# A change to a kernel

A Trainium2 kernel in raw Bass. Each change is traced through the code before it is run; then its result is given, and at the end why.

## The inputs

The reference program's inputs, by name, type and shape:

~~~text
x: float32 [3125, 128]
src: int32 [100000]
dst: int32 [100000]
edge_type_4: int32 [100000]
edge_weight: float32 [100000]
L0_gnn_W1w: float32 [128, 128]
L0_gnn_W1b: float32 [128]
L0_gnn_U1w: float32 [128, 128]
L0_gnn_U1b: float32 [128]
L0_gnn_W2w: float32 [128, 128]
L0_gnn_W2b: float32 [128]
L0_gnn_U2w: float32 [128, 128]
L0_gnn_U2b: float32 [128]
L0_gnn_W3w: float32 [128, 128]
L0_gnn_W3b: float32 [128]
L0_gnn_U3w: float32 [128, 128]
L0_gnn_U3b: float32 [128]
L0_gnn_bn_g: float32 [128]
L0_gnn_bn_b: float32 [128]
L0_gnn_m_w0: float32 [128, 128]
L0_gnn_m_b0: float32 [128]
L0_gnn_m_bng: float32 [128]
L0_gnn_m_bnb: float32 [128]
L0_gnn_m_w1: float32 [128, 128]
L0_gnn_m_b1: float32 [128]
L1_gnn_W: float32 [4, 128, 128]
L1_gnn_attn_src: float32 [4, 4, 32]
L1_gnn_attn_dst: float32 [4, 4, 32]
L1_gnn_bias: float32 [128]
L1_gnn_ln_gamma: float32 [128]
L1_gnn_ln_beta: float32 [128]
L2_gnn_q_w: float32 [128, 128]
L2_gnn_q_b: float32 [128]
L2_gnn_k_w: float32 [128, 128]
L2_gnn_v_w: float32 [128, 128]
L2_gnn_out_w: float32 [128, 128]
L2_gnn_out_b: float32 [128]
L2_gnn_g1: float32 [128]
L2_gnn_b1: float32 [128]
L2_gnn_lin1_w: float32 [512, 128]
L2_gnn_lin1_b: float32 [512]
L2_gnn_lin2_w: float32 [128, 512]
L2_gnn_lin2_b: float32 [128]
L2_gnn_g2: float32 [128]
L2_gnn_b2: float32 [128]
L3_gnn_Wm: float32 [257, 128]
L3_gnn_bm: float32 [128]
L3_gnn_W1: float32 [256, 128]
L3_gnn_b1: float32 [128]
L3_gnn_W2: float32 [128, 128]
L3_gnn_b2: float32 [128]
~~~

## The kernel

This version passes the check below. Parts that the changes do not touch are left out, as marked.

~~~python
from contextlib import ExitStack, contextmanager
import concourse.bass as bass
from concourse import mybir
F32 = mybir.dt.float32
BF16 = mybir.dt.bfloat16
I32 = mybir.dt.int32
ALU = mybir.AluOpType
ACT = mybir.ActivationFunctionType
AX = mybir.AxisListType
P = 128
N, D, E = 3125, 128, 100000
NB = -(-N // P)
NP = NB * P
TAIL = N - (NB - 1) * P
HALF = 14
BODY = 2 * HALF
TURNS = 28
T = BODY * TURNS
EP = P * T
LAST = E - (P - 1) * T
assert EP >= E and 0 < LAST <= T
RING = 4
# ... lines 23 to 30 stand in the diff
FF = 4
# ... lines 32 to 37 stand in the diff
REALCH = [(c, min(512, N - c)) for c in range(0, N, 512)]
TRANSPOSED = ["L0_gnn_W1w", "L0_gnn_U1w", "L0_gnn_W2w", "L0_gnn_U2w", "L0_gnn_W3w", "L0_gnn_U3w",
# ... lines 40 to 50 left out
def spread(ap, axis, shape):
    return ap.unsqueeze(axis).broadcast_to(shape)
def hold(eng, sem, value):
    eng.wait_ge(sem, value)
    eng.nop(nofuse=True)
# ... lines 56 to 58 left out
    def sem(name):
        sems.append(nc.alloc_semaphore(f"{of}_{name}"))
        return sems[-1]
# ... lines 62 to 66 left out
def allocate(nc, ctx):
    m = Memory()
    def sb(name, shape, dt=F32):
        return ctx.enter_context(nc.sbuf_tensor(name, shape, dt))
    def dram(name, shape, dt=F32):
        return nc.dram_tensor(name, shape, dt, kind="Internal").ap()
    m.src = sb("src", [P, T + AHEAD], I32)
    m.src_rel = sb("src_rel", [P, T + AHEAD], I32)
# ... lines 75 to 87 left out
    m.ident = sb("ident", [P, P])
    m.spare = sb("spare", [P, 1])
    m.lower = sb("lower", [P, P])
    m.tri = sb("tri", [P, P])
    m.ones = sb("ones", [P, P])
    m.eps = sb("eps", [P, 1])
    m.wt = sb("wt", [P, SLOTS, P])
    m.cols = sb("cols", [P, len(COLUMNS)])
    m.lin1_b = sb("lin1_b", [P, FF])
    m.rows = sb("rows", [P, len(ROWS), D])
    m.w_rel = sb("w_rel", [P, REL, D])
# ... lines 99 to 106 stand in the diff
    m.rows1 = dram("rows1", [EP + 1 + P, R1])
    m.rows2 = dram("rows2", [EP + 1 + P, R2])
    m.rows3 = dram("rows3", [EP + 1 + P, D])
    m.table1 = dram("table1", [NP * REL, HS])
    m.dst1 = dram("dst1", [NP, RH])
    m.query2 = dram("query2", [NP, D])
    m.table2 = dram("table2", [NP, 2 * D])
    m.table3 = dram("table3", [NP, D])
    return m
class Arena:
    def __init__(self, m):
        self.m, self.at = m, 0
    def __call__(self, *shape, dt=F32):
        n = 1
        for s in shape:
            n *= s
# ... lines 123 to 129 stand in the diff
            ap = ap.rearrange("p (a b) -> p a b", b=shape[1])
        if len(shape) == 3:
            ap = ap.rearrange("p (a b c) -> p a b c", b=shape[1], c=shape[2])
        return ap
def setup_phase(nc, m, I):
    with phase(nc, "setup_phase") as sem:
        A = Arena(m)
        dst = A(T, dt=I32)
        typ = A(T, dt=I32)
        dstf = A(T)
        typf = A(T)
        lo_i = A(T, dt=I32)
        hi_i = A(T, dt=I32)
        lo = A(T, dt=BF16)
        hi = A(T, dt=BF16)
        same = A(T)
        prev_last = A(1, dt=I32)
        prev_lastf = A(1)
        iota = A(P, dt=BF16)
        iota_i = A(P, dt=I32)
# ... lines 150 to 155 left out
        deg, tot, incl, end1, tmp, ones_nb = (A(NB) for _ in range(6))
        count, firstf, whole = A(1), A(1), A(1)
# ... lines 158 to 163 stand in the diff
        l_w, l_small = sem("weights_loaded"), sem("small_loaded")
        zeroed, tabs_zeroed = sem("scratch_zeroed"), sem("tables_zeroed")
        prep = sem("edge_parts")
        hot_free = [sem(f"hot_free{h}") for h in range(2)]
        hot_made = [sem(f"hot_made{h}") for h in range(2)]
        deg_done, cum_done, whole_done = sem("degrees_counted"), sem("degrees_summed"), sem("whole_spread")
# ... lines 170 to 175 stand in the diff
        with nc.Block() as block:
            @block.gpsimd
            def _(eng):
                eng.memset(zeros, 0.0).then_inc(const, 1)
                eng.iota(iota_i, [[1, P]], base=0, channel_multiplier=0).then_inc(const, 1)
                eng.memset(nul, 0.0).then_inc(const, 1)
                eng.memset(m.ones[:, :], 1.0).then_inc(const, 1)
                eng.wait_ge(const, 4)
                eng.affine_select(out=m.ident[:, :], in_=m.ones[:, :], compare_op=ALU.is_equal, fill=0.0, base=0,
# ... lines 185 to 187 left out
                eng.affine_select(out=m.tri[:, :], in_=m.ones[:, :], compare_op=ALU.is_ge, fill=0.0, base=0,
                                  pattern=[[1, P]], channel_multiplier=-1).then_inc(const, 1)
                eng.iota(spare_start, [[P, NB]], base=EP, channel_multiplier=1,
                         allow_small_or_imprecise_dtypes=True).then_inc(const, 1)
                eng.iota(m.spare[:, :], [[1, 1]], base=NP, channel_multiplier=1,
                         allow_small_or_imprecise_dtypes=True).then_inc(const, 1)
                eng.iota(spare_row, [[1, 1]], base=EP + 1, channel_multiplier=1,
                         allow_small_or_imprecise_dtypes=True).then_inc(const, 1)
                eng.iota(lane_base, [[1, 1]], base=-1, channel_multiplier=T,
                         allow_small_or_imprecise_dtypes=True).then_inc(const, 1)
# ... lines 198 to 205 stand in the diff
                for b in range(NB):
                    eng.indirect_dma_start(out=m.seg_rows[:, :],
                                           out_offset=bass.IndirectOffsetOnAxis(ap=m.start[:, b:b + 1], axis=0),
                                           in_=m.xN[:, b, :], in_offset=None).then_inc(scattered, 16)
                eng.wait_ge(scattered, 16 * NB)
# ... lines 211 to 217 stand in the diff
                    eng.dma_start(tile[127:128, 0:LAST], I[name][127 * T:E].rearrange("(p t) -> p t", p=1)).then_inc(s, 16)
                eng.dma_start(prev_last[1:P, :], I["dst"][0:(P - 1) * T].rearrange("(p t) -> p t", t=T)[:, T - 1:T],
# ... lines 220 to 231 stand in the diff
                    eng.dma_start(w_nat[:, s, :], I[name]).then_inc(l_w, 16)
                eng.dma_start(w_nat[:, LIN1:LIN2, :], I["L2_gnn_lin1_w"].rearrange("(j o) i -> o j i", o=P)).then_inc(l_w, 16)
                eng.dma_start(w_nat[:, LIN2:SLOTS, :], I["L2_gnn_lin2_w"].rearrange("o (j i) -> o j i", i=P)).then_inc(l_w, 16)
                eng.wait_ge(const, 1)
                eng.wait_ge(l_dst, 48)
                with eng.Fori(0, TURNS) as i:
                    eng.dma_start(lanes(m.seg_rows)[:, bass.ds(i * BODY, BODY), :].rearrange("p t f -> p (t f)"), zeros).then_inc(zeroed, 16)
                for c, name in enumerate(COLUMNS):
                    eng.dma_start(m.cols[:, c:c + 1], I[name].rearrange("(p a) -> p a", a=1), allow_slow_non_contiguous=True).then_inc(l_small, 16)
                eng.dma_start(m.lin1_b[:, :], I["L2_gnn_lin1_b"].rearrange("(j p) -> p j", p=P), allow_slow_non_contiguous=True).then_inc(l_small, 16)
                for r, name in enumerate(ROWS):
                    eng.dma_start(m.rows[:, r, :], I[name].partition_broadcast(P)).then_inc(l_small, 16)
                eng.dma_start(m.w_rel[:, :, :], I["L1_gnn_W"].rearrange("r i o -> i r o")).then_inc(l_small, 16)
# ... lines 245 to 250 stand in the diff
                for k, (c, w) in enumerate(CHUNKS):
                    eng.wait_ge(xt_done, k + 1)
                    eng.activation(m.xT[:, c:c + w], ps[:, k % 2, 0:w], ACT.Copy).then_inc(xt_kept, 1)
                eng.wait_ge(l_small, 16 * SMALL)
                eng.wait_ge(zeroed, 16 * ZEROS)
                for j in range(TABS):
                    eng.dma_start(m.tabs[j][0:NP, :].rearrange("(p r) f -> p (r f)", p=P), zeros[:, 0:NB * D]).then_inc(tabs_zeroed, 16)
# ... lines 258 to 264 stand in the diff
                with eng.Fori(0, TURNS) as i:
                    for h in range(2):
                        eng.wait_ge(hot_made[h], 2 * i + 2)
                        for j in range(HALF):
                            t = eng.matmul(ps[:, 7, 0:NB], hot_lo[h][:, j, :], hot_hi[h][:, j, :], start=False, stop=False,
                                           skip_group_check=True)
# ... lines 271 to 273 left out
                eng.matmul(ps[:, 6, 0:NB], m.tri[:, :], deg, start=True, stop=True)
# ... lines 275 to 280 stand in the diff
                        t = eng.transpose(ps[:, g, k * P:k * P + P], w_nat[:, 4 * g + k, :], m.ident[:, :])
                    t.then_inc(wt_done, 1)
                eng.wait_ge(l_x, 32)
                for k, (c, w) in enumerate(CHUNKS):
# ... lines 285 to 287 left out
                    for b in range(w // P):
                        t = eng.transpose(ps[:, k % 2, b * P:b * P + P], m.xN[:, c // P + b, :], m.ident[:, :])
                    t.then_inc(xt_done, 1)
            @block.vector
            def _(eng):
                eng.memset(dst[96:P, LAST:T], NP - 1).then_inc(fixed, 1)
                eng.memset(m.src[:, LAST:T + AHEAD], 0).then_inc(fixed, 1)
                eng.memset(typ[96:P, LAST:T], 0).then_inc(fixed, 1)
                eng.memset(m.val[96:P, LAST:T], 0.0).then_inc(fixed, 1)
                eng.memset(prev_last, -1).then_inc(fixed, 1)
                eng.memset(m.xN[:, NB - 1, :], 0.0).then_inc(fixed, 1)
                eng.wait_ge(l_dst, 48)
                eng.tensor_copy(dstf, dst).then_inc(prep, 1)
                eng.tensor_scalar(lo_i, dst, P - 1, None, ALU.bitwise_and).then_inc(prep, 1)
                eng.tensor_scalar(hi_i, dst, 7, None, ALU.logical_shift_right).then_inc(prep, 1)
                eng.wait_ge(prep, S_LOI)
# ... lines 304 to 310 stand in the diff
                    for h in range(2):
                        eng.wait_ge(hot_free[h], i + 1)
                        eng.tensor_tensor(hot_lo[h], spread(iota, 1, [P, HALF, P]),
                                          spread(lo[:, bass.ds(i * BODY + h * HALF, HALF)], 2, [P, HALF, P]), ALU.is_equal).then_inc(hot_made[h], 1)
                        eng.tensor_tensor(hot_hi[h], spread(iota[:, 0:NB], 1, [P, HALF, NB]),
                                          spread(hi[:, bass.ds(i * BODY + h * HALF, HALF)], 2, [P, HALF, NB]), ALU.is_equal).then_inc(hot_made[h], 1)
                n = S_PREV
                def step(ins):
                    nonlocal n
                    n += 1
                    ins.then_inc(prep, 1)
                    eng.wait_ge(prep, n)
                    return n
# ... lines 324 to 341 left out
                step(eng.tensor_tensor(m.keep[:, 0:1], dstf[:, 0:1], prev_lastf, ALU.is_equal))
                step(eng.memset(m.keep[:, T:T + BODY], 0.0))
                step(eng.tensor_scalar(m.reset[:, :], m.keep[:, :], -1.0, BIG, ALU.add, ALU.mult))
                step(eng.tensor_scalar(same, dstf, dstf[:, 0:1], None, ALU.is_equal))
                step(eng.tensor_reduce(count, same, AX.X, ALU.add))
                step(eng.tensor_tensor(firstf, count, lane_base, ALU.add))
                step(eng.tensor_copy(m.first_end[:, :], firstf))
                step(eng.tensor_tensor(firstf, firstf, spare_row, ALU.subtract))
# ... lines 350 to 420 stand in the diff
                eng.wait_ge(cleared, 1)
                for k in range(RH // 4):
                    eng.dma_start(m.seg_dst[0:EP, :].rearrange("(p t) f -> p (t f)", p=P)[:, k * T * 4:(k + 1) * T * 4],
                                  zeros[:, 0:T * 4]).then_inc(dst_cleared, 16)
                eng.wait_ge(dst_cleared, 16 * (RH // 4))
            @block.gpsimd
            def _(eng):
                eng.indirect_dma_start(out=xr[1][:, HALF - 1, :], out_offset=None, in_=I["x"],
                                       in_offset=bass.IndirectOffsetOnAxis(ap=m.lane_first[:, 0:1], axis=0)).then_inc(first, 16)
                eng.wait_ge(cleared, 1)
# ... lines 431 to 531 stand in the diff
        self.eng, self.sem, self.n = eng, sem, start
    def put(self, ins):
        ins.then_inc(self.sem, 1)
        self.n += 1
    def wait(self):
        self.eng.wait_ge(self.sem, self.n)
    def then(self, ins):
        self.put(ins)
        self.wait()
# ... lines 541 to 543 left out
    for step in range(len(CHUNKS) + len(stages) - 1):
# ... lines 545 to 547 left out
def layer0_nodes(nc, m, I):
    with phase(nc, "layer0_nodes") as sem:
        A = Arena(m)
        big = A(8 * NP)
        agg = [big[:, j * NP:(j + 1) * NP].rearrange("p (b f) -> p b f", f=D) for j in range(TABS)]
        aggT, uT, rT, oT = (big[:, j * NP:(j + 1) * NP] for j in range(4, 8))
        fT, hT, gT, h2T = (big[:, j * NP:(j + 1) * NP] for j in (1, 2, 3, 1))
        y = agg[0]
        bias = A(3)
        st_b = A(len(REALCH), 6)
        mv_b = A(2)
        sd_b, scale, shift = A(1), A(1), A(1)
# ... lines 560 to 563 left out
        fold = A(REL * D)
        w_att = A(2 * RH)
        ed = A(NB, RH)
        tab = [A(REL, HS) for _ in range(TAB_TILES)]
        ps = m.psum
        wt, col = m.wt, m.cols
        def c(name):
            k = COLUMNS.index(name)
# ... lines 572 to 577 stand in the diff
        agg_made = sem("agg_made")
        agg_t, agg_k = sem("agg_turned"), sem("agg_kept")
        u_sum, u_made = sem("u_summed"), sem("u_made")
        r_sum, r_made, rx_made = sem("r_summed"), sem("r_made"), sem("rx_made")
        f_sum, f_made, o_made = sem("f_summed"), sem("f_made"), sem("o_made")
# ... lines 583 to 596 left out
        with nc.Block() as block:
# ... lines 598 to 614 left out
            def _(eng):
                for b in range(NB):
                    eng.wait_ge(ed_made, b + 1)
                    eng.indirect_dma_start(out=m.seg_dst, out_offset=bass.IndirectOffsetOnAxis(ap=m.start[:, b:b + 1], axis=0),
                                           in_=ed[:, b, :], in_offset=None).then_inc(scattered, 16)
                eng.wait_ge(scattered, 16 * NB)
            @block.tensor
# ... lines 622 to 648 stand in the diff
                eng.wait_ge(agg_k, NCH)
                for k, (at, n) in enumerate(CHUNKS):
# ... lines 651 to 654 left out
                eng.wait_ge(u_made, NCH)
# ... lines 656 to 679 left out
                eng.wait_ge(r_made, NCH)
                eng.wait_ge(f_made, NCH)
# ... lines 682 to 684 left out
            def _(eng):
# ... lines 686 to 703 stand in the diff
                for k, (at, n) in enumerate(CHUNKS):
                    eng.activation(hT[:, at:at + n], oT[:, at:at + n], ACT.Relu, bias=shift, scale=scale).then_inc(h_made, 1)
                for k, (at, n) in enumerate(CHUNKS):
                    eng.wait_ge(g_sum, k + 1)
                    eng.activation(gT[:, at:at + n], ps[:, k % 2, 0:n], ACT.Identity, bias=c("L0_gnn_m_b0")).then_inc(g_made, 1)
                eng.wait_ge(var2, 1)
                eng.activation(sd_b, mv_b[:, 1:2], ACT.Sqrt, bias=m.eps[:, 0:1]).then_inc(root2, 1)
# ... lines 711 to 729 left out
            def _(eng):
                v = Steps(eng, vec)
                for k, (a, b) in enumerate((("W1b", "U1b"), ("W2b", "U2b"), ("W3b", "U3b"))):
                    v.put(eng.tensor_tensor(bias[:, k:k + 1], c("L0_gnn_" + a), c("L0_gnn_" + b), ALU.add))
                eng.wait_ge(attn_in, 32)
                for k in range(2):
                    v.then(eng.tensor_tensor(fold, m.w_rel[:, :, :].rearrange("p r f -> p (r f)"), attn[:, k, :], ALU.mult))
                    v.then(eng.tensor_reduce(w_att[:, k * RH:(k + 1) * RH], fold.rearrange("p (a d) -> p a d", d=D1), AX.X, ALU.add))
                eng.engine_nop().then_inc(att_made, 1)
                v.then(eng.tensor_tensor(m.xN[:, :, :], m.xN[:, :, :], spread(m.rows[:, ROWS.index("L0_gnn_m_b1"), :], 1, [P, NB, D]), ALU.add))
# ... lines 740 to 747 stand in the diff
                    eng.tensor_tensor(rT[:, at:at + n], rT[:, at:at + n], m.xT[:, at:at + n], ALU.mult).then_inc(rx_made, 1)
                def moments(made, x, k):
                    at, n = REALCH[k]
# ... lines 751 to 804 left out
        self.before = before
# ... lines 806 to 808 left out
COLS = HALF + 1
# ... lines 810 to 819 left out
    return eng.scalar_tensor_tensor(out=gap, in0=top, scalar=FLOOR, in1=e, op0=ALU.max, op1=ALU.subtract)
# ... lines 821 to 826 left out
def layer1_edges(nc, m, I):
    with phase(nc, "layer1_edges") as sem:
        A = Arena(m)
        states = A(2 * HALF * R1)
        rows = [states[:, h * HALF * R1:(h + 1) * HALF * R1].rearrange("p (t f) -> p t f", f=R1) for h in range(2)]
# ... lines 832 to 841 left out
        sums = [A(RH, COLS) for _ in range(2)]
# ... lines 843 to 848 left out
        hot = [A(HALF, REL) for _ in range(2)]
        idx = [A(HALF, dt=I32) for _ in range(RING)]
# ... lines 851 to 854 left out
        scored, weighed, summed = sem("score_steps"), sem("weight_steps"), sem("sum_steps")
        exped, hot_made, masked, filled = sem("exponentials"), sem("relations_staged"), sem("features_apart"), sem("state_columns_filled")
        marks, kept = sem("resets_staged"), sem("keeps_staged")
        staged = [sem(f"indices_staged{k}") for k in range(RING)]
# ... lines 859 to 874 left out
        with nc.Block() as block:
# ... lines 876 to 887 left out
            def _(eng):
                eng.indirect_dma_start(out=ed_first, out_offset=None, in_=m.dst1,
                                       in_offset=bass.IndirectOffsetOnAxis(ap=m.lane_first[:, 0:1], axis=0)).then_inc(ed_first_in, 16)
                with eng.Fori(0, LOOPS) as i:
                    for k in range(RING):
# ... lines 893 to 895 left out
                        for j in range(HALF):
                            eng.indirect_dma_start(out=feat[k][:, j, :], out_offset=None, in_=m.table1,
                                                   in_offset=bass.IndirectOffsetOnAxis(ap=idx[k][:, j:j + 1], axis=0)).then_inc(landed[k], 16)
# ... lines 899 to 1046 left out
        A = Arena(m)
        W, C, H, DH = chunks * P, chunks, heads, P // heads
        R = W + 2 * C * H
# ... lines 1050 to 1052 left out
        add = [A(2, P) for _ in range(C)]
# ... lines 1054 to 1057 left out
        ps = m.psum
        row_in, fixed = sem("first_rows_landed"), sem("first_rows_fixed")
# ... lines 1060 to 1151 left out
        A = Arena(m)
# ... lines 1153 to 1162 left out
        ps = m.psum
# ... lines 1164 to 1315 left out
        A = Arena(m)
        kv = [A(HALF, 2 * D) for _ in range(RING)]
        q = [A(HALF, D) for _ in range(RING)]
        rows = [A(HALF, R2) for _ in range(2)]
# ... lines 1320 to 1328 left out
        idx = [A(HALF, dt=I32) for _ in range(RING)]
# ... lines 1330 to 1332 left out
        carried = sem("queries_carried")
        scored, summed = sem("score_steps"), sem("sum_steps")
        exped, filled = sem("exponentials"), sem("state_columns_filled")
        marks, kept = sem("resets_staged"), sem("keeps_staged")
        staged = [sem(f"indices_staged{k}") for k in range(RING)]
# ... lines 1338 to 1477 left out
        A = Arena(m)
# ... lines 1479 to 1491 left out
        sd_b, scale, shift = A(1), A(1), A(1)
# ... lines 1493 to 1495 left out
        ps = m.psum
# ... lines 1497 to 1730 left out
        A = Arena(m)
        feat = [A(HALF, D) for _ in range(2)]
        rows = [A(HALF, D) for _ in range(2)]
        resets, vals = A(BODY), A(BODY)
        idx = [A(HALF, dt=I32) for _ in range(2)]
        begun = sem("states_begun")
        steps = sem("edge_steps")
        staged = [sem(f"indices_staged{h}") for h in range(2)]
# ... lines 1739 to 1802 left out
        A = Arena(m)
# ... lines 1804 to 1806 left out
        agg = A(NB, D)
# ... lines 1808 to 1812 left out
        ps = m.psum
# ... lines 1814 to 1816 left out
        row_in, fixed = sem("first_rows_landed"), sem("first_rows_fixed")
# ... lines 1818 to 1967 left out
    arrays, I, outs = {}, {}, []
# ... lines 1969 to 1971 left out
        I[name] = nc.dram_tensor(f"in_{name}_dram", a.shape, _mybir.dt.from_np(a.dtype), kind="ExternalInput").ap()
# ... lines 1973 to 1979 left out
~~~

## The check

Each version is built for the chip and then run in the instruction-level simulator with its race detector on. The run must end, and the outputs must be finite and agree with the reference within bounds. A version can fail by a data race, a semaphore race, a deadlock, NaN or inf, wrong values, a read of memory that it has not written, or a refusal by the build. The simulator fills memory that was never written with NaN and refuses most reads of bytes that still belong to an earlier tile. The race detector takes semaphore waits and drains, with what follows from them, as order. Queue order serves between TensorE's matmuls and transposes, except in the row-tile case below; on another engine it does not order a compute instruction's write after an earlier compute instruction's read, whatever the distance. It also counts as data races, when nothing orders them, two engines on one PSUM bank and 32-partition quadrant, reads included; two matmuls from different row tiles of one tiling mode into one bank and quadrant; and two Pool instructions in which different Q7 cores both read or both write the same 16 partitions, the cores being counted from each operand's start partition. A wait on an engine's compute instruction covers its earlier compute instructions. Most reads of SBUF or PSUM bytes last written under another tensor's name are refused, padding included.

## Change 1, to the kernel above

~~~diff
--- before.py
+++ after.py
@@ -23,8 +23,15 @@
 LOOPS = T // (RING * HALF)
 AHEAD = RING * HALF
 assert T == LOOPS * RING * HALF
-SEVEN = 7
-TABS = 4
+GROUP = 3
+GROUPS = 6
+PER_HALF = GROUPS // 2
+POOLED = GROUP * GROUPS
+PLACED = BODY - POOLED
+HOTS = 5
+TABS = 3
+SLOT = 132
+assert PLACED % HOTS == 0 and POOLED % TABS == 0 and GROUP == TABS
 REL, H1, D1 = 4, 4, 32
 RH = REL * H1
 H2, D2 = 8, 16
@@ -32,6 +39,7 @@
 R1 = REL * D + 2 * RH
 R2 = D + 2 * H2
 HS = D + H1
+ARENA = 35040
 BIG = 1e30
 EPS = 1e-5
 CHUNKS = [(c, min(512, NP - c)) for c in range(0, NP, 512)]
@@ -99,8 +107,12 @@
     m.w3 = sb("w3", [P, 5, D])
     m.edge_w = sb("edge_w", [P, D])
     m.lane_end = sb("lane_end", [P, R1])
-    m.arena = sb("arena", [P, 35040])
+    m.order_w = sb("order_w", [P, 1])
+    m.order_top = sb("order_top", [P, 1])
+    m.arena = sb("arena", [P, ARENA])
     m.psum = ctx.enter_context(nc.psum_tensor("psum", [P, 8, 512], F32))
+    m.node_ids = m.arena[:, ARENA - N:ARENA]
+    m.src_lanes = dram("src_lanes", [T + 1, P])
     m.seg_rows = dram("seg_rows", [EP + NP, D])
     m.seg_dst = dram("seg_dst", [EP + NP, RH])
     m.tabs = [dram(f"tab{j}", [NP + P, D]) for j in range(TABS)]
@@ -123,7 +135,7 @@
         words = n if dt != BF16 else -(-n // 2)
         ap = self.m.arena[:, self.at:self.at + words]
         self.at += words
-        assert self.at <= 35040, self.at
+        assert self.at <= ARENA, self.at
         if dt != F32:
             ap = ap.bitcast(dt)
         if len(shape) == 2:
@@ -158,6 +170,9 @@
         zeros = A(BODY * D)
         neutral = A(R1 + D)
         w_nat = A(SLOTS, P)
+        srcf = A(T)
+        turned_src = A(T // SRCB, P)
+        order_i = A(2, dt=I32)
         fixed = sem("fixed_parts_set")
         const = sem("constants_made")
         l_dst, l_edge, l_x, l_prev = sem("dst_loaded"), sem("edges_loaded"), sem("x_loaded"), sem("prev_loaded")
@@ -170,6 +185,8 @@
         wt_done, wt_kept = sem("weights_turned"), sem("weights_kept")
         xt_done, xt_kept = sem("x_turned"), sem("x_kept")
         scattered = sem("x_scattered")
+        l_src, srcf_made = sem("src_loaded"), sem("src_as_float")
+        src_done, src_kept, src_stored = sem("src_turned"), sem("src_kept"), sem("src_stored")
         ps = m.psum
         WGROUPS = SLOTS // 4
         (S_DSTF, S_LOI, S_HII, S_LO, S_HI, S_PREV) = range(1, 7)
@@ -198,8 +215,12 @@
                 eng.memset(m.eps[:, :], EPS).then_inc(const, 1)
                 eng.memset(ones_nb, 1.0).then_inc(const, 1)
                 eng.memset(neutral[:, 0:R1], 0.0).then_inc(const, 1)
-                eng.wait_ge(const, 14)
+                eng.iota(order_i[:, 0:1], [[1, 1]], base=127 + 63, channel_multiplier=-1).then_inc(const, 1)
+                eng.iota(order_i[:, 1:2], [[1, 1]], base=127 - 63, channel_multiplier=1).then_inc(const, 1)
+                eng.wait_ge(const, 16)
                 eng.memset(neutral[:, R1 - RH:R1 + D], -BIG).then_inc(const, 1)
+                eng.iota(m.node_ids, [[1, N]], base=0, channel_multiplier=0,
+                         allow_small_or_imprecise_dtypes=True)
                 eng.wait_ge(l_x, 32)
                 eng.wait_ge(zeroed, 16 * ZEROS)
                 eng.wait_ge(prep, S_START)
@@ -211,7 +232,7 @@
             @block.sync
             def _(eng):
                 eng.wait_ge(fixed, 6)
-                for tile, name, s in ((dst, "dst", l_dst), (m.src[:, 0:T], "src", l_edge),
+                for tile, name, s in ((dst, "dst", l_dst), (m.src[:, 0:T], "src", l_src),
                                       (typ, "edge_type_4", l_edge), (m.val[:, :], "edge_weight", l_edge)):
                     eng.dma_start(tile[0:112, :], I[name][0:112 * T].rearrange("(p t) -> p t", t=T)).then_inc(s, 16)
                     eng.dma_start(tile[112:127, :], I[name][112 * T:127 * T].rearrange("(p t) -> p t", t=T)).then_inc(s, 16)
@@ -220,12 +241,15 @@
                               allow_slow_non_contiguous=True).then_inc(l_prev, 16)
                 eng.dma_start(m.xN[:, 0:NB - 1, :], I["x"][0:(NB - 1) * P, :].rearrange("(b p) f -> p b f", p=P)).then_inc(l_x, 16)
                 eng.dma_start(m.xN[0:TAIL, NB - 1, :], I["x"][(NB - 1) * P:N, :]).then_inc(l_x, 16)
-                eng.wait_ge(const, 15)
+                eng.wait_ge(const, 17)
                 eng.dma_start(m.rows1[EP:EP + 1, :], neutral[0:1, 0:R1]).then_inc(zeroed, 16)
                 eng.dma_start(m.rows2[EP:EP + 1, :], neutral[0:1, R1 - RH - D - H2:R1 - RH + H2]).then_inc(zeroed, 16)
                 eng.dma_start(m.rows3[EP:EP + 1, :], neutral[0:1, R1:R1 + D]).then_inc(zeroed, 16)
                 for rows, width in ((m.rows1, R1), (m.rows2, R2), (m.rows3, D)):
                     eng.dma_start(rows[EP + 1:EP + 1 + P, :], zeros[:, 0:width]).then_inc(zeroed, 16)
+                eng.wait_ge(src_kept, 2)
+                eng.dma_start(m.src_lanes[0:T, :].rearrange("(b p) l -> p b l", p=SRCB), turned_src[0:SRCB]).then_inc(src_stored, 16)
+                eng.wait_ge(src_stored, 16)
             @block.scalar
             def _(eng):
                 for s, name in enumerate(TRANSPOSED):
@@ -245,6 +269,13 @@
                 for k, (name, at) in enumerate((("L3_gnn_Wm", 0), ("L3_gnn_Wm", D), ("L3_gnn_W1", 0), ("L3_gnn_W1", D), ("L3_gnn_W2", 0))):
                     eng.dma_start(m.w3[:, k, :], I[name][at:at + D, :]).then_inc(l_small, 16)
                 eng.dma_start(m.edge_w[:, :], I["L3_gnn_Wm"][2 * D, :].partition_broadcast(P)).then_inc(l_small, 16)
+                eng.wait_ge(l_src, 48)
+                eng.wait_ge(fixed, 6)
+                eng.activation(srcf, m.src[:, 0:T], ACT.Copy).then_inc(srcf_made, 1)
+                eng.wait_ge(src_done, 1)
+                for k, n in enumerate((4, T // SRCB - 4)):
+                    eng.activation(turned_src[0:SRCB, 4 * k:4 * k + n, :], ps[0:SRCB, 3 + k, 0:n * P].rearrange("p (a b) -> p a b", b=P),
+                                   ACT.Copy).then_inc(src_kept, 1)
                 for g in range(WGROUPS):
                     eng.wait_ge(wt_done, g + 1)
                     eng.activation(m.wt[:, 4 * g:4 * g + 4, :], ps[:, g, :].rearrange("p (a b) -> p a b", b=P), ACT.Copy).then_inc(wt_kept, 1)
@@ -258,7 +289,7 @@
                 eng.wait_ge(tabs_zeroed, 16 * TABS)
             @block.tensor
             def _(eng):
-                eng.wait_ge(const, 15)
+                eng.wait_ge(const, 17)
                 eng.matmul(ps[:, 7, 0:NB], nul, nul[:, 0:NB], start=True, stop=False)
                 for h in range(2):
                     eng.nop().then_inc(hot_free[h], 1)
@@ -275,6 +306,11 @@
                 eng.matmul(ps[:, 6, 64:64 + NB], m.ones[:, :], deg, start=True, stop=True).then_inc(cum_done, 1)
                 eng.wait_ge(prep, S_WHOLE)
                 eng.matmul(ps[:, 5, 0:P], whole.broadcast_to([P, P]), m.ident[:, :], start=True, stop=True).then_inc(whole_done, 1)
+                eng.wait_ge(srcf_made, 1)
+                for b in range(T // SRCB):
+                    t = eng.transpose(ps[0:SRCB, 3 + b // 4, (b % 4) * P:(b % 4) * P + P], srcf[:, b * SRCB:(b + 1) * SRCB], m.ident[:, :])
+                t.then_inc(src_done, 1)
+                eng.wait_ge(src_kept, 2)
                 eng.wait_ge(l_w, 16 * (len(TRANSPOSED) + 2))
                 for g in range(WGROUPS):
                     for k in range(4):
@@ -304,7 +340,9 @@
                 eng.tensor_copy(lo, lo_i).then_inc(prep, 1)
                 eng.wait_ge(prep, S_HII)
                 eng.tensor_copy(hi, hi_i).then_inc(prep, 1)
-                eng.wait_ge(const, 15)
+                eng.wait_ge(const, 17)
+                eng.tensor_scalar(m.order_w[:, :].bitcast(I32), order_i[:, 0:1], 23, None, ALU.logical_shift_left)
+                eng.tensor_scalar(m.order_top[:, :].bitcast(I32), order_i[:, 1:2], 23, None, ALU.logical_shift_left)
                 eng.tensor_copy(iota, iota_i).then_inc(prep, 1)
                 eng.wait_ge(prep, S_PREV)
                 with eng.Fori(0, TURNS) as i:
@@ -350,71 +388,89 @@
                 step(eng.tensor_tensor(firstf, firstf, m.keep[:, 0:1], ALU.mult))
                 step(eng.tensor_tensor(m.first_fix[:, :], firstf, spare_row, ALU.add))
                 step(eng.tensor_copy(m.lane_first[:, :], dst[:, 0:1]))
-                eng.wait_ge(l_edge, 16 * 9)
-                step(eng.tensor_copy(same, m.src[:, 0:T]))
+                eng.wait_ge(l_edge, 16 * 6)
+                eng.wait_ge(srcf_made, 1)
                 step(eng.tensor_copy(typf, typ))
-                step(eng.scalar_tensor_tensor(out=m.src_rel[:, 0:T], in0=same, scalar=float(REL), in1=typf, op0=ALU.mult, op1=ALU.add))
+                step(eng.scalar_tensor_tensor(out=m.src_rel[:, 0:T], in0=srcf, scalar=float(REL), in1=typf, op0=ALU.mult, op1=ALU.add))
                 step(eng.memset(m.src_rel[:, T:T + AHEAD], 0))
                 for r in range(REL):
                     step(eng.tensor_scalar(m.other_rel[:, :, r], typf, float(r), -BIG, ALU.not_equal, ALU.mult))
                 eng.wait_ge(whole_done, 1)
                 step(eng.tensor_scalar(m.whole_neg[:, :], ps[:, 5, 0:P], -1.0, BIG, ALU.add, ALU.mult))
+SRCB = 112
 S_DEG = 7
 S_START = 16
 S_WHOLE = 20
 ZEROS = TURNS + 6
 SMALL = len(COLUMNS) + 1 + len(ROWS) + 1 + 5 + 1
+def grouped(g):
+    first = (g // PER_HALF) * HALF + 5 * (g % PER_HALF)
+    return list(range(first, first + GROUP))
+def placed(g):
+    last = grouped(g)[-1]
+    return [s for s in (last + 1, last + 2) if s // HALF == last // HALF]
+def through(g):
+    return (placed(g) or grouped(g))[-1] + 1
 def layer0_edges(nc, m, I):
     with phase(nc, "layer0_edges") as sem:
         A = Arena(m)
         xr = [A(HALF, D) for _ in range(2)]
-        xv = [A(SEVEN, D) for _ in range(2)]
-        eq = [A(SEVEN, P) for _ in range(2)]
-        before = A(SEVEN, P)
-        rows = [A(SEVEN, D) for _ in range(4)]
-        idx = [A(SEVEN, dt=I32) for _ in range(4)]
+        xv = [A(GROUP, SLOT) for _ in range(2)]
+        xp = [A(D) for _ in range(HOTS)]
+        keys = [A(PER_HALF, GROUP * P) for _ in range(2)]
+        eq = [A(GROUP, P) for _ in range(2)]
+        rows = [A(GROUP, SLOT) for _ in range(GROUPS)]
+        idx = [A(GROUP, dt=I32) for _ in range(GROUPS)]
+        hot = [A(N) for _ in range(HOTS)]
         srcs = A(BODY)
         vals = A(BODY)
         keeps = A(BODY)
         to_spare = A(BODY)
-        rank = A(SEVEN)
-        ranks = A(SEVEN)
+        order_floor = A(1)
+        repeat = A(GROUP)
+        zeros = A(T * 4)
+        assert A.at <= ARENA - N
         ps = m.psum
-        def spread_bank(u):
-            return ps[:, 2 * (u % 2):2 * (u % 2) + 2, :].rearrange("p a (b c) -> p (a b) c", c=P)[:, 0:SEVEN, :]
-        def sum_bank(u):
-            return ps[:, 4 + 2 * (u % 2):6 + 2 * (u % 2), :].rearrange("p a (b c) -> p (a b) c", c=P)[:, 0:SEVEN, :]
+        sums = ps[:, 7, 0:GROUP * SLOT].rearrange("p (k c) -> p k c", c=SLOT)
         first = sem("lane_first_row")
         landed = [sem(f"x_rows_landed{h}") for h in range(2)]
+        keys_in = [sem(f"keys_landed{h}") for h in range(2)]
         carried = sem("x_carried")
         staged = sem("marks_staged")
         vals_staged = sem("weights_staged")
         weighed = sem("x_weighed")
-        sources = sem("sources_spread")
         eq_made = sem("eq_made")
-        ranked = sem("ranks")
+        hot_made = sem("one_hots_made")
+        put = sem("columns_placed")
+        ranked = sem("rows_named")
         summed = sem("rows_summed")
         kept = sem("rows_kept")
         added = [sem(f"added{j}") for j in range(TABS)]
-        UN = BODY // SEVEN
-        RANK = 5
-        zeros = A(T * 4)
         cleared = sem("zeros_set")
+        order_set = sem("order_set")
         dst_cleared = sem("dst_scores_cleared")
-        unit_added = sem("units_added")
+        group_added = sem("groups_added")
         with nc.Block() as block:
             @block.sync
             def _(eng):
                 def load(h, t):
                     eng.dma_start(xr[h], lanes(m.seg_rows)[:, t, :]).then_inc(landed[h], 16)
+                def load_keys(h, t):
+                    eng.dma_start(keys[h], m.src_lanes[t, :].rearrange("(g k) l -> g (k l)", k=5)[:, 0:GROUP * P].partition_broadcast(P)).then_inc(keys_in[h], 16)
                 load(0, bass.ds(0, HALF))
+                load_keys(0, bass.ds(0, HALF + 1))
+                load_keys(1, bass.ds(HALF, HALF + 1))
                 with eng.Fori(0, TURNS - 1) as i:
                     hold(eng, carried, i * BODY + 2)
                     hold(eng, weighed, i * BODY + 1)
                     load(1, bass.ds(i * BODY + HALF, HALF))
+                    hold(eng, eq_made, i * GROUPS + PER_HALF + 1)
+                    load_keys(0, bass.ds(i * BODY + BODY, HALF + 1))
                     hold(eng, carried, i * BODY + HALF + 2)
                     hold(eng, weighed, i * BODY + HALF + 1)
                     load(0, bass.ds(i * BODY + BODY, HALF))
+                    hold(eng, eq_made, i * GROUPS + GROUPS + 1)
+                    load_keys(1, bass.ds(i * BODY + BODY + HALF, HALF + 1))
                 hold(eng, carried, (TURNS - 1) * BODY + 2)
                 hold(eng, weighed, (TURNS - 1) * BODY + 1)
                 load(1, bass.ds((TURNS - 1) * BODY + HALF, HALF))
@@ -431,101 +487,123 @@
                 for j in range(TABS):
                     eng.dma_start(m.tabs[j][NP:NP + P, :], zeros[:, 0:D]).then_inc(added[j], 16)
                 with eng.Fori(0, TURNS) as i:
-                    for u in range(UN):
-                        eng.wait_ge(kept, i * UN + u + 3)
-                        eng.wait_ge(ranked, (i * UN + u + 1) * RANK + 1)
-                        for k in range(SEVEN):
-                            s = u * SEVEN + k
-                            j = s % TABS
-                            hold(eng, added[j], 16 * (i * (BODY // TABS) + s // TABS) + 16)
-                            if k == TABS - 1:
-                                eng.nop().then_inc(unit_added, 1)
-                            eng.indirect_dma_start(out=m.tabs[j], out_offset=bass.IndirectOffsetOnAxis(ap=idx[u][:, k:k + 1], axis=0),
-                                                   in_=rows[u][:, k, :], in_offset=None, compute_op=ALU.add).then_inc(added[j], 16)
+                    for g in range(GROUPS):
+                        eng.wait_ge(kept, i * GROUPS + g + 2)
+                        eng.wait_ge(ranked, (i * GROUPS + g + 1) * 2 + 1)
+                        for k in range(GROUP):
+                            hold(eng, added[k], 16 * (i * GROUPS + g) + 16)
+                            if k == GROUP - 1:
+                                eng.nop().then_inc(group_added, 1)
+                            eng.indirect_dma_start(out=m.tabs[k], out_offset=bass.IndirectOffsetOnAxis(ap=idx[g][:, k:k + 1], axis=0),
+                                                   in_=rows[g][:, k, 0:D], in_offset=None, compute_op=ALU.add).then_inc(added[k], 16)
                 for j in range(TABS):
-                    eng.wait_ge(added[j], 16 + 16 * (TURNS * BODY // TABS))
+                    eng.wait_ge(added[j], 16 + 16 * TURNS * GROUPS)
             @block.vector
             def _(eng):
                 eng.memset(zeros, 0.0).then_inc(cleared, 1)
-                eng.engine_nop().then_inc(unit_added, UN)
+                eng.tensor_scalar(order_floor, m.order_w[:, 0:1], 2.5, None, ALU.mult).then_inc(order_set, 1)
+                for b in range(2):
+                    eng.tensor_copy(xv[b][:, :, D:D + 1], spread(m.order_w[:, 0:1], 1, [P, GROUP, 1])).then_inc(order_set, 1)
+                eng.wait_ge(order_set, 3)
+                eng.engine_nop().then_inc(group_added, GROUPS)
                 eng.engine_nop().then_inc(carried, 1)
                 eng.engine_nop().then_inc(ranked, 1)
-                eng.engine_nop().then_inc(eq_made, 2)
+                eng.engine_nop().then_inc(eq_made, 1)
                 eng.wait_ge(first, 16)
+                def name_rows(i, v):
+                    at = (i * GROUPS + v) * 2
+                    cols = slice(grouped(v)[0], grouped(v)[-1] + 1)
+                    eng.wait_ge(kept, i * GROUPS + v + 2)
+                    eng.wait_ge(ranked, at + 1)
+                    eng.scalar_tensor_tensor(out=repeat, in0=rows[v][:, :, D], scalar=order_floor, in1=to_spare[:, cols],
+                                             op0=ALU.is_gt, op1=ALU.mult).then_inc(ranked, 1)
+                    eng.wait_ge(ranked, at + 2)
+                    eng.wait_ge(group_added, i * GROUPS + v + 2)
+                    eng.tensor_tensor(idx[v], repeat, srcs[:, cols], ALU.add).then_inc(ranked, 1)
                 with eng.Fori(0, TURNS) as i:
                     eng.wait_ge(carried, i * BODY + 1)
-                    hold(eng, ranked, i * UN * RANK + 1)
+                    hold(eng, ranked, i * GROUPS * 2 + 1)
                     eng.tensor_copy(keeps, m.keep[:, bass.ds(i * BODY, BODY)]).then_inc(staged, 1)
                     eng.tensor_copy(srcs, m.src[:, bass.ds(i * BODY, BODY)]).then_inc(staged, 1)
                     eng.wait_ge(staged, 3 * i + 2)
                     eng.tensor_scalar(to_spare, srcs, -1.0, m.spare[:, 0:1], ALU.mult, ALU.add).then_inc(staged, 1)
                     eng.wait_ge(staged, 3 * i + 3)
-                    for u in range(UN):
-                        h = u // 2
-                        if u % 2 == 0:
+                    n = 0
+                    for g in range(GROUPS):
+                        h = g // PER_HALF
+                        if g % PER_HALF == 0:
                             eng.wait_ge(landed[h], 16 * i + 16)
-                        for k in range(SEVEN):
-                            s = u * SEVEN + k
+                        for s in grouped(g) + placed(g):
                             j = s % HALF
                             prev = xr[h][:, j - 1, :] if j else xr[1 - h][:, HALF - 1, :]
                             eng.wait_ge(carried, i * BODY + s + 1)
                             eng.scalar_tensor_tensor(out=xr[h][:, j, :], in0=prev, scalar=keeps[:, s:s + 1], in1=xr[h][:, j, :],
                                                      op0=ALU.mult, op1=ALU.add).then_inc(carried, 1)
-                        eng.wait_ge(sources, i * UN + u + 1)
-                        eng.wait_ge(summed, i * UN + u + 1)
-                        eng.tensor_tensor(eq[u % 2], spread_bank(u), spread(srcs[:, u * SEVEN:(u + 1) * SEVEN], 2, [P, SEVEN, P]),
-                                          ALU.is_equal).then_inc(eq_made, 1)
-                        eng.wait_ge(eq_made, i * UN + u + 3)
-                        eng.wait_ge(ranked, (i * UN + u) * RANK + 1)
-                        at = (i * UN + u) * RANK
-                        eng.tensor_tensor(before, eq[u % 2], spread(m.lower[:, :], 1, [P, SEVEN, P]), ALU.mult).then_inc(ranked, 1)
-                        eng.wait_ge(ranked, at + 2)
-                        eng.tensor_reduce(rank, before, AX.X, ALU.add).then_inc(ranked, 1)
-                        eng.wait_ge(ranked, at + 3)
-                        eng.tensor_scalar(ranks, rank, 1.0, None, ALU.min).then_inc(ranked, 1)
-                        eng.wait_ge(ranked, at + 4)
-                        eng.tensor_tensor(ranks, ranks, to_spare[:, u * SEVEN:(u + 1) * SEVEN], ALU.mult).then_inc(ranked, 1)
-                        eng.wait_ge(ranked, at + 5)
-                        eng.wait_ge(unit_added, i * UN + u + 2)
-                        eng.tensor_tensor(idx[u], ranks, srcs[:, u * SEVEN:(u + 1) * SEVEN], ALU.add).then_inc(ranked, 1)
+                        eng.wait_ge(keys_in[h], 16 * i + 16)
+                        eng.wait_ge(summed, i * GROUPS + g + 1)
+                        at = grouped(g)[0]
+                        eng.tensor_tensor(eq[g % 2], keys[h][:, g % PER_HALF, :].rearrange("p (k l) -> p k l", l=P),
+                                          spread(srcs[:, at:at + GROUP], 2, [P, GROUP, P]), ALU.is_equal).then_inc(eq_made, 1)
+                        for s in placed(g):
+                            eng.wait_ge(put, i * PLACED + n + 1)
+                            eng.tensor_scalar(hot[n % HOTS], m.node_ids, srcs[:, s:s + 1], None, ALU.is_equal).then_inc(hot_made, 1)
+                            n += 1
+                        if g:
+                            name_rows(i, g - 1)
+                    name_rows(i, GROUPS - 1)
             @block.tensor
             def _(eng):
+                eng.wait_ge(cleared, 1)
+                for c, (_, w) in enumerate(CHUNKS):
+                    eng.matmul(ps[:, c, 0:w], zeros[:, 0:P], zeros[:, 0:w], start=True, stop=False, skip_group_check=True)
                 eng.nop().then_inc(summed, 2)
+                eng.nop().then_inc(put, HOTS)
+                eng.wait_ge(order_set, 3)
                 with eng.Fori(0, TURNS) as i:
-                    eng.wait_ge(staged, 3 * i + 3)
-                    for u in range(UN + 1):
-                        if u < UN:
-                            eng.wait_ge(eq_made, i * UN + u + 1)
-                            for k in range(SEVEN):
-                                s = u * SEVEN + k
-                                t = eng.matmul(spread_bank(u)[:, k, :], srcs[:, s:s + 1].broadcast_to([P, P]), m.ident[:, :], start=True, stop=True)
-                            t.then_inc(sources, 1)
-                        if u > 0:
-                            v = u - 1
-                            eng.wait_ge(eq_made, i * UN + v + 3)
-                            eng.wait_ge(weighed, i * BODY + (v + 1) * SEVEN + 1)
-                            eng.wait_ge(kept, i * UN + v + 1)
-                            for k in range(SEVEN):
-                                t = eng.matmul(sum_bank(v)[:, k, :], eq[v % 2][:, k, :], xv[v % 2][:, k, :], start=True, stop=True)
-                            t.then_inc(summed, 1)
+                    n = 0
+                    for g in range(GROUPS):
+                        eng.wait_ge(eq_made, i * GROUPS + g + 2)
+                        eng.wait_ge(weighed, i * BODY + grouped(g)[-1] + 2)
+                        eng.wait_ge(kept, i * GROUPS + g + 1)
+                        for k in range(GROUP):
+                            t = eng.matmul(sums[:, k, 0:D + 1], eq[g % 2][:, k, :], xv[g % 2][:, k, 0:D + 1], start=True, stop=True)
+                        t.then_inc(summed, 1)
+                        for s in placed(g):
+                            eng.wait_ge(hot_made, i * PLACED + n + 1)
+                            eng.wait_ge(weighed, i * BODY + s + 2)
+                            for c, (lo, w) in enumerate(REALCH):
+                                t = eng.matmul(ps[:, c, 0:w], xp[n % HOTS], hot[n % HOTS][:, lo:lo + w], start=False, stop=False,
+                                               skip_group_check=True)
+                            t.then_inc(put, 1)
+                            n += 1
             @block.scalar
             def _(eng):
                 eng.nop().then_inc(weighed, 1)
-                eng.nop().then_inc(kept, 2)
+                eng.nop().then_inc(kept, 1)
+                eng.wait_ge(order_set, 3)
+                def keep_rows(i, v):
+                    eng.wait_ge(summed, i * GROUPS + v + 3)
+                    eng.wait_ge(group_added, i * GROUPS + v + 2)
+                    eng.activation(rows[v][:, :, 0:D + 1], sums[:, :, 0:D + 1], ACT.Copy).then_inc(kept, 1)
                 with eng.Fori(0, TURNS) as i:
+                    hold(eng, weighed, i * BODY + 1)
                     eng.activation(vals, m.val[:, bass.ds(i * BODY, BODY)], ACT.Copy).then_inc(vals_staged, 1)
                     eng.wait_ge(vals_staged, i + 1)
-                    for u in range(UN + 1):
-                        if u < UN:
-                            eng.wait_ge(carried, i * BODY + (u + 1) * SEVEN + 1)
-                            for k in range(SEVEN):
-                                s = u * SEVEN + k
-                                eng.activation(xv[u % 2][:, k, :], xr[s // HALF][:, s % HALF, :], ACT.Copy, scale=vals[:, s:s + 1]).then_inc(weighed, 1)
-                        if u > 0:
-                            v = u - 1
-                            eng.wait_ge(summed, i * UN + v + 3)
-                            eng.wait_ge(unit_added, i * UN + v + 2)
-                            eng.activation(rows[v], sum_bank(v), ACT.Copy).then_inc(kept, 1)
+                    n = 0
+                    for g in range(GROUPS):
+                        h = g // PER_HALF
+                        eng.wait_ge(summed, i * GROUPS + g + 1)
+                        for k, s in enumerate(grouped(g)):
+                            eng.wait_ge(carried, i * BODY + s + 2)
+                            eng.activation(xv[g % 2][:, k, 0:D], xr[h][:, s % HALF, :], ACT.Copy, scale=vals[:, s:s + 1]).then_inc(weighed, 1)
+                        for s in placed(g):
+                            eng.wait_ge(carried, i * BODY + s + 2)
+                            eng.wait_ge(put, i * PLACED + n + 1)
+                            eng.activation(xp[n % HOTS], xr[h][:, s % HALF, :], ACT.Copy, scale=vals[:, s:s + 1]).then_inc(weighed, 1)
+                            n += 1
+                        if g:
+                            keep_rows(i, g - 1)
+                    keep_rows(i, GROUPS - 1)
 TAB_TILES = 4
 class Steps:
     def __init__(self, eng, sem, start=0):
@@ -572,6 +650,10 @@
             return col[:, k:k + 1]
         def w(name):
             return wt[:, TRANSPOSED.index(name), :]
+        def u_bank(k):
+            return k - 1 if k % 2 else 7
+        def f_bank(k):
+            return 1 + 2 * (k % 2)
         tabs_in = [sem(f"tables_landed{k}") for k in range(len(CHUNKS))]
         attn_in = sem("attention_landed")
         vec = sem("vector_steps")
@@ -622,27 +704,29 @@
             def _(eng):
                 def turn_sum(k):
                     eng.wait_ge(agg_made, k + 1)
-                    if k >= 2:
-                        eng.wait_ge(agg_k, k - 1)
                     for n, b in enumerate(range(*blocks(k))):
-                        t = eng.transpose(ps[:, k % 2, n * P:(n + 1) * P], agg[0][:, b, :], m.ident[:, :])
+                        t = eng.matmul(ps[:, k, n * P:(n + 1) * P], agg[0][:, b, :], m.ident[:, :], start=False, stop=True,
+                                       skip_group_check=True)
                     t.then_inc(agg_t, 1)
                 def gates(k):
                     at, n = CHUNKS[k]
-                    u, r = ps[:, 2 + k % 2, 0:n], ps[:, 4 + k % 2, 0:n]
-                    if k >= 2:
+                    u, r = ps[:, u_bank(k), 0:n], ps[:, k, 0:n]
+                    if k % 2:
+                        eng.wait_ge(r_made, k)
+                    elif k:
                         eng.wait_ge(u_made, k - 1)
-                        eng.wait_ge(r_made, k - 1)
                     eng.matmul(u, w("L0_gnn_U1w"), m.xT[:, at:at + n], start=True, stop=False)
+                    eng.wait_ge(agg_k, k + 1)
                     eng.matmul(r, w("L0_gnn_U2w"), m.xT[:, at:at + n], start=True, stop=False)
-                    eng.wait_ge(agg_k, k + 1)
                     eng.matmul(u, w("L0_gnn_W1w"), aggT[:, at:at + n], start=False, stop=True).then_inc(u_sum, 1)
                     eng.matmul(r, w("L0_gnn_W2w"), aggT[:, at:at + n], start=False, stop=True).then_inc(r_sum, 1)
                 in_turns((turn_sum, gates))
                 for k, (at, n) in enumerate(CHUNKS):
-                    f = ps[:, 6 + k % 2, 0:n]
+                    f = ps[:, f_bank(k), 0:n]
                     if k >= 2:
                         eng.wait_ge(f_made, k - 1)
+                    else:
+                        eng.wait_ge(r_made, f_bank(k) + 1)
                     eng.matmul(f, w("L0_gnn_W3w"), aggT[:, at:at + n], start=True, stop=False)
                     eng.wait_ge(rx_made, k + 1)
                     eng.matmul(f, w("L0_gnn_U3w"), rT[:, at:at + n], start=False, stop=True).then_inc(f_sum, 1)
@@ -686,18 +770,18 @@
                 def turned_sum(k):
                     at, n = CHUNKS[k]
                     eng.wait_ge(agg_t, k + 1)
-                    eng.activation(aggT[:, at:at + n], ps[:, k % 2, 0:n], ACT.Copy).then_inc(agg_k, 1)
+                    eng.activation(aggT[:, at:at + n], ps[:, k, 0:n], ACT.Copy).then_inc(agg_k, 1)
                 def gates(k):
                     at, n = CHUNKS[k]
                     eng.wait_ge(u_sum, k + 1)
-                    eng.activation(uT[:, at:at + n], ps[:, 2 + k % 2, 0:n], ACT.Relu, bias=bias[:, 0:1]).then_inc(u_made, 1)
+                    eng.activation(uT[:, at:at + n], ps[:, u_bank(k), 0:n], ACT.Relu, bias=bias[:, 0:1]).then_inc(u_made, 1)
                     eng.wait_ge(r_sum, k + 1)
-                    eng.activation(rT[:, at:at + n], ps[:, 4 + k % 2, 0:n], ACT.Relu, bias=bias[:, 1:2]).then_inc(r_made, 1)
+                    eng.activation(rT[:, at:at + n], ps[:, k, 0:n], ACT.Relu, bias=bias[:, 1:2]).then_inc(r_made, 1)
                 eng.wait_ge(vec, 3)
                 in_turns((turned_sum, gates))
                 for k, (at, n) in enumerate(CHUNKS):
                     eng.wait_ge(f_sum, k + 1)
-                    eng.activation(fT[:, at:at + n], ps[:, 6 + k % 2, 0:n], ACT.Tanh, bias=bias[:, 2:3]).then_inc(f_made, 1)
+                    eng.activation(fT[:, at:at + n], ps[:, f_bank(k), 0:n], ACT.Tanh, bias=bias[:, 2:3]).then_inc(f_made, 1)
                 eng.wait_ge(var1, 1)
                 eng.activation(sd_b, mv_b[:, 1:2], ACT.Sqrt, bias=m.eps[:, 0:1]).then_inc(root1, 1)
                 eng.wait_ge(scale1, 1)
@@ -740,8 +824,7 @@
                 for k, (at, n) in enumerate(CHUNKS):
                     a = [t[:, at // P:(at + n) // P, :] for t in agg]
                     eng.wait_ge(tabs_in[k], 16 * TABS)
-                    v.put(eng.tensor_tensor(a[0], a[0], a[1], ALU.add))
-                    v.then(eng.tensor_tensor(a[2], a[2], a[3], ALU.add))
+                    v.then(eng.tensor_tensor(a[0], a[0], a[1], ALU.add))
                     eng.tensor_tensor(a[0], a[0], a[2], ALU.add).then_inc(agg_made, 1)
                 for k, (at, n) in enumerate(CHUNKS):
                     eng.wait_ge(r_made, k + 1)
~~~

### Trace

1. Hunks in order.
   - Constants: SEVEN goes; GROUP=3, GROUPS=6, PER_HALF=3, POOLED=18, PLACED=10, HOTS=5, TABS=3, SLOT=132, ARENA=35040.
   - Memory: `order_w`, `order_top`, DRAM `src_lanes` [785,128], and `node_ids` over the last 3125 words of `arena`.
   - setup_phase: `srcf`, `turned_src`, `order_i`; two iotas raise `const` to 17; a `node_ids` iota; `src` moves to `l_src`; transposes into banks 3 and 4; a store to `src_lanes`.
   - layer0_edges: rewritten. Columns are grouped (summed in bank 7, then scattered) or placed (one-hot matmuls accumulating in banks 0 to 6).
   - layer0_nodes: three tables, sums added onto banks 0 to 6, new `u_bank` and `f_bank`.

2. Setup counts. The old code waited for 14 and then 15; two added iotas give 16, and the neutral memset gives 17. Sync, tensor and vector all wait for 17. `l_edge` now carries typ and val, three DMAs each: 96 = 16*6. `l_src` carries three: 48. The removed `same` step lies after the step that `S_WHOLE` needs, and `step` recounts `n` itself. These agree.

3. Who orders the unsignalled writes? The iota into `m.node_ids` and both shifts into `order_w`/`order_top` carry no `then_inc`. The shifts precede later `prep` increments on the same engine, and the vector waits for those. The iota has no such follower; its order to layer0_edges rests on the phase's end, which is left out. Each phase already hands data and buffers on with no printed cross-phase semaphore, so a Block end that joins the engines is what the printed structure uses. A residual doubt stays here.

4. `src` path. Scalar waits `l_src` 48 and `fixed` 6, then converts int32 to `srcf`. Tensor transposes 784/112 = 7 blocks, four in bank 3 and three in bank 4, output [112,128]. Scalar waits `src_done`, copies 4 and 3 blocks, and tensor waits `src_kept` 2 before weight group 0. No other printed access hits banks 3 and 4 meanwhile. The DMA view "(b p) l -> p b l" puts lane l, step b*112+p in row b*112+p, matching `turned_src`. Could this cycle? Scalar waits for nothing of tensor before `srcf_made`; vector waits `srcf_made` only after tensor's `S_WHOLE` is supplied. No cycle.

5. Bounds of `src_lanes`. Row 784 is never written. The last key load starts at 26*28+42 = 770 with 15 rows, to 785, within the tensor; the view with k=5 keeps three rows of each five, so rows 770-772, 775-777, 780-782. The unwritten row is not touched.

6. Arena in layer0_edges: 3584+792+640+2304+768+2376+18+15625+112+4+3136 = 29359 words, below 35040-3125 = 31915. `node_ids` is clear of the phase's tiles, and both are the name `arena`.

7. Columns. grouped: 0-2, 5-7, 10-12, 14-16, 19-21, 24-26. placed: 3-4, 8-9, 13, 17-18, 22-23, 27. Together 28 in ascending order, so `carried` and `weighed` counts by s stay valid: after s they are 28i+s+2.

8. Keys. `eq_made` starts at 1. Sync reloads `keys[0]` after 6i+4, that is groups 0-2 of turn i, and `keys[1]` after 6i+7. Each `keys_in[h]` gets 1+27 loads, and turn 27 needs 448 = 28*16. Only one load per semaphore is in flight. Sync order at i=0: xr[1], keys[0], xr[0], keys[1]; vector needs xr[1] for s=14 and its keys were loaded up front. No stall.

9. Sums, N = 6i+g. Tensor waits `eq_made` N+2, `weighed`, and `kept` N+1, meaning scalar has emptied bank 7 of N-1. Vector overwrites eq[N%2] after `summed` N+1, i.e. N-2 done; scalar overwrites xv likewise. Scalar weighs N before keep_rows(N-1), which waits `summed` N+2, i.e. N-1 done. Tensor's N-1 needs kept N-2, already issued. Turn end: keep_rows(5) waits for group 5's sum, whose kept 4 is done. It progresses.

10. Placed, q = 10i+n. `put` starts at 5; q+1 means q-5 finished, freeing hot[n%5] and xp[n%5]. q-5 belongs three groups earlier, so neither scalar nor vector waits on tensor work that waits on them.

11. Reuse of rows and idx. `group_added` starts at 6; at group M, k=2, the holds show M-1's three adds landed, count 7+M. Writing group V waits V+2, so M=V-5 and V-6 is complete. V=5 needs 7, from group 0, whose kept and ranked precede. Vector's own read of rows[v] column D is covered too: the Pool had waited `ranked` for M before that nop.

12. Is duplicate naming right? order_w is 2^(63-p), exponent field 190-p, always in 63..190. The summed column is below 2w apart from rounding to 2w when no lower lane matches, and at least 3w when one does; the threshold is 2.5w. Repeats go to NP+p, distinct rows, so indices within one DMA are unique, as the Trainium skill's page on DMA bandwidth and descriptors requires. Each table takes its next add after the previous one's full semaphore count.

13. Same-engine hazards on vector. `srcs`, `keeps` and `to_spare` are rewritten after `hold(eng, ranked, i * GROUPS * 2 + 1)`, whose last increment follows every earlier read on that queue. `repeat` is rewritten after at+1. `vals` is guarded by a hold on `weighed`.

14. PSUM accumulation. Tensor zero-fills banks 0 to 6 with start=True over all CHUNKS widths, including 0:128 of bank 6; one-hots use REALCH (53 in the last). By the Trainium skill's PSUM page a start clears only its own bank's bits, so bank 7's starts leave banks 0-6 alone. turn_sum then adds agg through the identity with start=False. The bits are still set, assuming no unseen phase between uses these banks.

15. Node banks. gates(0): u in 7, r in 0 after agg_k 1. k=1: u in 0 after r_made 1. k=2: u in 7 after u_made 1. k=5: u in 4 after r_made 5. k=6: u in 7 after u_made 5. r always follows agg_k k+1. f uses 1 after r_made 2 and 3 after r_made 4, then f_made k-1. Bank 0 and 1 reuse by g follows scalar's Relu into hT, behind all Tanh reads; the tensor lines there are partly left out.

16. Table sum: `v.then` waits for a0+a1 before a0+a2, so the read is ordered. The scalar's `vec` 3 concerns the bias steps before it.

17. Weighing: no fault was followed to an end. The riskiest new access is turn_sum accumulating over PSUM left from the prior phase, closed by the zeroing `start=True` loop over CHUNKS; next is the unsignalled `node_ids` iota, resting on the unseen phase end. The forecast is that it passes.

Verdict before the run: it passes the check (chance of passing: 77 in 100).

### Result

The version passed the check. It also gave the right result on a Trainium2 chip.

## Why change 1 passed

A near version failed with a data race:

~~~text
PsumBankConflict: PSUM bank conflict (core 0): Activation READ(psum) and the earlier DVE READ(psum) both use PSUM bank 7, partitions 0-31, and nothing orders them: the earlier instruction is DVE instruction #188 and engine Activation is only synchronized with DVE instructions through #184.
[cut]
~~~

From that version to this one:

~~~diff
--- before.py
+++ after.py
@@ -420,5 +420,5 @@
         keys = [A(PER_HALF, GROUP * P) for _ in range(2)]
         eq = [A(GROUP, P) for _ in range(2)]
-        rows = [A(GROUP, D) for _ in range(GROUPS)]
+        rows = [A(GROUP, SLOT) for _ in range(GROUPS)]
         idx = [A(GROUP, dt=I32) for _ in range(GROUPS)]
         hot = [A(N) for _ in range(HOTS)]
@@ -496,5 +496,5 @@
                                 eng.nop().then_inc(group_added, 1)
                             eng.indirect_dma_start(out=m.tabs[k], out_offset=bass.IndirectOffsetOnAxis(ap=idx[g][:, k:k + 1], axis=0),
-                                                   in_=rows[g][:, k, :], in_offset=None, compute_op=ALU.add).then_inc(added[k], 16)
+                                                   in_=rows[g][:, k, 0:D], in_offset=None, compute_op=ALU.add).then_inc(added[k], 16)
                 for j in range(TABS):
                     eng.wait_ge(added[j], 16 + 16 * TURNS * GROUPS)
@@ -514,7 +514,7 @@
                     at = (i * GROUPS + v) * 2
                     cols = slice(grouped(v)[0], grouped(v)[-1] + 1)
-                    eng.wait_ge(summed, i * GROUPS + v + 3)
+                    eng.wait_ge(kept, i * GROUPS + v + 2)
                     eng.wait_ge(ranked, at + 1)
-                    eng.scalar_tensor_tensor(out=repeat, in0=sums[:, :, D], scalar=order_floor, in1=to_spare[:, cols],
+                    eng.scalar_tensor_tensor(out=repeat, in0=rows[v][:, :, D], scalar=order_floor, in1=to_spare[:, cols],
                                              op0=ALU.is_gt, op1=ALU.mult).then_inc(ranked, 1)
                     eng.wait_ge(ranked, at + 2)
@@ -566,5 +566,4 @@
                         eng.wait_ge(weighed, i * BODY + grouped(g)[-1] + 2)
                         eng.wait_ge(kept, i * GROUPS + g + 1)
-                        eng.wait_ge(ranked, (i * GROUPS + g) * 2 + 1)
                         for k in range(GROUP):
                             t = eng.matmul(sums[:, k, 0:D + 1], eq[g % 2][:, k, :], xv[g % 2][:, k, 0:D + 1], start=True, stop=True)
@@ -586,5 +585,5 @@
                     eng.wait_ge(summed, i * GROUPS + v + 3)
                     eng.wait_ge(group_added, i * GROUPS + v + 2)
-                    eng.activation(rows[v], sums[:, :, 0:D], ACT.Copy).then_inc(kept, 1)
+                    eng.activation(rows[v][:, :, 0:D + 1], sums[:, :, 0:D + 1], ACT.Copy).then_inc(kept, 1)
                 with eng.Fori(0, TURNS) as i:
                     hold(eng, weighed, i * BODY + 1)
~~~

The easiest place to break was PSUM bank 7, where `sums` holds each group's features and, in column `D`, the order weight. The vector engine needs that column to name rows; the scalar engine needs the features.

In the near version both read the bank. `name_rows` read `sums[:, :, D]` and `keep_rows` read `sums[:, :, 0:D]`, each after `summed` reached `i * GROUPS + v + 3`. That orders both after the matmuls, but not against each other. The message names an Activation read and an earlier DVE read of bank 7, with Activation synchronized only through #184 against #188; these two lines are the only Activation and DVE reads of bank 7 in the phase, and the repair takes the DVE read off the bank.

Here the scalar engine alone reads bank 7: `eng.activation(rows[v][:, :, 0:D + 1], sums[:, :, 0:D + 1], ACT.Copy)` carries the weight into SBUF. The vector engine waits `kept` at `i * GROUPS + v + 2`, which group v's copy supplies because `kept` starts at 1, and reads `rows[v][:, :, D]`. Tensor's `kept` wait at `i * GROUPS + g + 1` then covers the bank's only reader, so its `ranked` wait could go.

The rule comes from the message and from the Trainium skill's PSUM page: two engines on one bank and quadrant collide, reads included.

The trace in hindsight. The deciding facts are in steps 9 and 11: `kept` N+1 means scalar has emptied bank 7, and vector's column `D` read is of `rows[v]`. The trace never says outright that scalar is now bank 7's only reader during the loop, and step 17 ranks another access as riskiest, so the real risk is closed only in part.

Steps 2, 3, 14 and 15 lean on left-out lines. In the simulator the pass settles the unsignalled `node_ids` iota of step 3 and the surviving PSUM sums of step 14. Step 6 totals only layer0_edges; whether setup's tiles reach the `node_ids` words was not checked, and setup's total cannot be formed from the printed lines.

To carry over. When a change packs values for two engines into one PSUM bank, list every reader of the bank and check that a wait orders each pair, reads included; a shared wait on the producer does not.
